# A change to a kernel

A Trainium2 kernel in raw Bass. Each change is traced through the code before it is run; then its result is given, and at the end why.

## The inputs

The reference program's inputs, by name, type and shape:

~~~text
x: float32 [1250, 512]
src: int32 [40000]
dst: int32 [40000]
edge_type_4: int32 [40000]
L0_gnn_self_W: float32 [512, 512]
L0_gnn_self_b: float32 [512]
L0_gnn_rel_W: float32 [4, 512, 512]
L0_gnn_rel_b: float32 [4, 512]
L0_gnn_ln1_w: float32 [512]
L0_gnn_ln1_b: float32 [512]
L0_gnn_W1: float32 [512, 1024]
L0_gnn_b1: float32 [1024]
L0_gnn_W2: float32 [1024, 512]
L0_gnn_b2: float32 [512]
L0_gnn_ln2_w: float32 [512]
L0_gnn_ln2_b: float32 [512]
L0_mix_Wq: float32 [512, 512]
L0_mix_bq: float32 [512]
L0_mix_Wk: float32 [512, 512]
L0_mix_bk: float32 [512]
L0_mix_Wv: float32 [512, 512]
L0_mix_bv: float32 [512]
L0_mix_Wp: float32 [512, 512]
L0_mix_bp: float32 [512]
L0_ffn_w_gate: float32 [1408, 512]
L0_ffn_w_up: float32 [1408, 512]
L0_ffn_w_down: float32 [512, 1408]
~~~

## The kernel

This version passes the check below. Parts that the changes do not touch are left out, as marked.

~~~python
from contextlib import ExitStack
import numpy as np
import concourse.bass as bass
from concourse import mybir
F32, F32R, F16, I32 = mybir.dt.float32, mybir.dt.float32r, mybir.dt.float16, mybir.dt.int32
ALU, ACT, AX = mybir.AluOpType, mybir.ActivationFunctionType, mybir.AxisListType
EPS = 1e-5
N, D, E, R, HEADS = 1250, 512, 40000, 4, 8
P = 128
T, NT = 10, 125
C = D // P
DH = D // HEADS
FF1, FFN = 2 * D, 1408
K1, KF = FF1 // P, FFN // P
GROUPS_PER_TILE, GW = 4, 32
G = T * GROUPS_PER_TILE
ETILES = (E + P - 1) // P
EB = (ETILES + P - 1) // P
ROUND, HALF = 10, 5
KEY = 2048
NO_DST = 4095.0
XSCALE = 1024.0
CH = [(0, 418), (418, 834), (834, 1250)]
CHW = 418
def program(nc, a, out):
    x, src, dst, typ = a["x"], a["src"], a["dst"], a["edge_type_4"]
    xg = nc.dram_tensor("xn_parts", (N, 2 * D), F16).ap()
    top = ExitStack()
    with top:
        def sem(name):
            return top.enter_context(nc.semaphore(name))
        def tensors(stack):
            return lambda name, shape, dt=F32: stack.enter_context(nc.sbuf_tensor(name, shape, dt))
        bank = [top.enter_context(nc.psum_tensor(f"bank{i}", [P, 512], F32)) for i in range(8)]
        sb = tensors(top)
        ident = sb("ident", [P, P])
        epsc = sb("epsc", [P, 1])
        bmask = sb("bmask", [P, P])
        st = ExitStack()
        sb = tensors(st)
        ctxbd = sb("ctxbd", [P, 4, P])
        ksumbd = sb("ksumbd", [P, 4, P])
        st.close()
        sb = tensors(top)
        wrawP = [sb(f"wrawP{s}", [P, C * P]) for s in range(2)]
        pair = sb("pair", [P, 2, P])
        b1c = sb("b1c", [P, K1])
        lnst = sb("lnst", [NT, T, 6])
        lnst4 = sb("lnst4", [NT, T, C, 6])
        lnmv = sb("lnmv", [NT, T, 2])
        lnsd = sb("lnsd", [NT, T])
        lnrs = sb("lnrs", [NT, T])
        lnsh = sb("lnsh", [NT, T])
        st = ExitStack()
        sb = tensors(st)
        wrawA = [sb(f"wrawA{s}", [P, K1 * P]) for s in range(2)]
        tmpA = [sb(f"tmpA{s}", [P, CHW]) for s in range(2)]
        at = sb("at", [P, CHW])
        b2 = sb("b2", [NT, D])
        st.close()
        sb = tensors(top)
        yx = sb("yx", [NT, T, D])
        qs = sb("qs", [P, 5, KF])
        low = ExitStack()
        sb = tensors(low)
        xn = sb("xn", [NT, T, D])
        qT = sb("qT", [P, C, N])
        st = ExitStack()
        sb = tensors(st)
# ... lines 70 to 88 left out
        sb = tensors(st)
        ST = sb("ST", [P, C, R, P])
# ... lines 91 to 116 left out
        A = sb("A", [P, 4, GW])
# ... lines 118 to 131 left out
        sb = tensors(st)
# ... lines 133 to 135 left out
        sb = tensors(up)
# ... lines 137 to 142 left out
        sb = tensors(st)
        bcast2 = {n: sb("c_" + n, [NT, D]) for n in ("ln2_w", "ln2_b", "bp")}
# ... lines 145 to 147 left out
        sb = tensors(st)
# ... lines 149 to 151 left out
        sb = tensors(up)
# ... lines 153 to 163 left out
        sb = tensors(st)
# ... lines 165 to 171 left out
        N_CONSTS = 9
        QSTEPS = 8
        N_BOUND = 5 + 4 * EB
        s = {}
        def S(name):
            if name not in s:
                s[name] = sem(name)
            return s[name]
        xg_stored = [S("xg_stored0"), S("xg_stored1")]
        gathered = [S(f"gathered{k}") for k in range(ROUND)]
        PER_TILE = dict(
# ... lines 183 to 187 left out
        def cur(name, i, k=1):
            return PER_TILE[name] * (i + 1) + k
        def prev(name, i):
            return PER_TILE[name] * (i + 1)
        def start_credit(eng, names):
            for n in names:
                eng.sem_inc(S(n), PER_TILE[n])
        def transposes(dst_bank, src_of, n, rows, cols, width):
            for c in range(n):
                last = nc.tensor.transpose(dst_bank[0:cols, c * width:c * width + rows], src_of(c), ident[0:rows, 0:rows])
            return last
        def bview(b, n, w):
            return b[:, 0:n * w].rearrange("p (c w) -> p c w", c=n)
        TS, QK, SPS, AGG, CTX = bank[1], (bank[2], bank[3]), bank[4], bank[5], (bank[6], bank[7])
        TP = bank[0]
        SUMT = (TS, bank[3], TS, TS)
        CNT = bank[0][:, 504:505]
        DEG = bank[0][0:NT, 506:508]
        MARK = bank[0][:, 508:509]
        CREDIT = 4
        PASS_COUNTS = dict(loaded=0) | {k: CREDIT for k in ("whi", "wlo", "mm", "wT", "quant", "outT", "backT", "backed", "used")}
        class Pass:
            def __init__(self, name, U, K, src, raw, h, l, act, mode, q=None, outT=None):
                self.name, self.U, self.K, self.src, self.raw, self.h, self.l = name, U, K, src, raw, h, l
                self.act, self.mode, self.q, self.outT = act, mode, q, outT
# ... lines 213 to 224 left out
            def s(self, what, slot):
                return S(f"{self.name}_loaded{slot}" if what == "loaded" else f"pass_{what}{slot}")
            def cur(self, what, u, k=None):
                m = self.per[what]
                return u * m + (self.base[what] + (m if k is None else k))
            def prev(self, what, u):
                return u * self.per[what] + self.base[what]
        w1_src = lambda u, sl: a["L0_gnn_W1"].rearrange("(c p) f -> p c f", p=P)[:, :, bass.ds((2 * u + sl) * P, P)]
        w2_src = lambda u, sl: a["L0_gnn_W2"].rearrange("(c p) f -> p c f", p=P)[:, :, bass.ds((2 * u + sl) * P, P)]
        wp_src = lambda u, sl: a["L0_mix_Wp"][bass.ds((2 * u + sl) * P, P), :]
        gu_src = lambda u, sl: a[("L0_ffn_w_gate", "L0_ffn_w_up")[sl]][bass.ds(u * P, P), :]
        wd_src = lambda u, sl: a["L0_ffn_w_down"][bass.ds((2 * u + sl) * P, P), :]
        W1 = Pass("w1", 4, C, w1_src, wrawA, whA, wlA, (x1h, x1l), "gelu")
        W2 = Pass("w2", 2, K1, w2_src, wrawA, whA, wlA, (gh, gl), "w2", outT=outTA)
        WP = Pass("wp", 2, C, wp_src, wrawP, whA, wlA, (x1h, x1l), "mix", outT=outTA)
        GU = Pass("gu", KF, C, gu_src, wrawF, whF, wlF, (nh, nl), "gateup", q=wqF)
        WD = Pass("wd", 2, KF, wd_src, wrawD, whD, wlD, (hh, hl), "down", q=wqD, outT=outTD)
        TB = (bank[6], bank[7])
        XB = bank[3:6]
        MB = ((bank[0], bank[1], bank[2]), (bank[3], bank[4], bank[5]))
        PLO_W1 = 2 + 3 * 2 * W1.U
        LN2_HALF = T // 2
        ATTN_AT = [(0, 1), (1, 0), (1, 2)]
        def quant_at(p, u, sl, k):
            tiles_before = 2 * (p.base["quant"] - CREDIT)
            return u * (2 * QSTEPS) + ((tiles_before + sl + 1) * QSTEPS + k)
        def f32(v):
            return v.bitcast(F32)
        def pass_credit(eng, whats):
            for w in whats:
                for sl in range(2):
                    eng.sem_inc(S(f"pass_{w}{sl}"), CREDIT)
        CHAIN = [(p, u, sl) for p in (W2, WP) for u in range(p.U) for sl in range(2)]
        DOWN = [(WD, u, sl) for u in range(WD.U) for sl in range(2)]
        BACK = [(0, 4), (4, 8), (8, 10)]
        def tb_of(p, sl, ci):
            return (sl * len(p.chunks) + ci) % 2
        block = top.enter_context(nc.Block())
        @block.sync
        def _(sp):
            xv = x.rearrange("(t p) f -> p t f", p=NT)
            sp.dma_start(xn[0:112, :, :], xv[0:112, :, :]).then_inc(S("x_loaded"), 16)
            sp.dma_start(xn[112:NT, :, :], xv[112:NT, :, :]).then_inc(S("x_loaded"), 16)
            sp.wait_ge(S("epad"), 1)
            full = (EB - 1) * P
# ... lines 270 to 285 left out
            sp.dma_start(selfW[:, :, :], a["L0_gnn_self_W"].rearrange("(c p) f -> p c f", p=P)).then_inc(S("selfW_loaded"), 16)
            sp.dma_start(b1c[:, :], a["L0_gnn_b1"].rearrange("(c p) -> p c", p=P), allow_slow_non_contiguous=True).then_inc(S("biases_loaded"), 16)
            sp.wait_ge(S("wT_ps"), 3 * C)
            sp.wait_ge(S("bound_int"), 1)
# ... lines 290 to 294 left out
            def load(p, u, sl):
                sp.wait_ge(p.s(p.raw_free, sl), p.prev(p.raw_free, u))
                dst_ap = p.raw[sl][:, 0:p.K * P]
                if not p.transposed:
                    dst_ap = dst_ap.rearrange("p (k f) -> p k f", k=p.K)
                sp.dma_start(dst_ap, p.src(u, sl)).then_inc(p.s("loaded", sl), 16)
            def load_pass(p):
                with sp.Fori(0, p.U) as u:
                    for sl in range(2):
                        load(p, u, sl)
            def row(v):
                return a[v].rearrange("(o f) -> o f", o=1).broadcast_to([NT, D])
            sp.dma_start(b2[:, :], row("L0_gnn_b2")).then_inc(S("b2_loaded"), 16)
            load_pass(W1)
            load_pass(W2)
            sp.wait_ge(S("pair_ready"), W1.U)
            load_pass(WP)
            for sl in range(2):
                sp.wait_ge(W2.s("wlo", sl), W2.cur("wlo", W2.U - 1))
            sp.dma_start(yx[0:112, :, :], xv[0:112, :, :]).then_inc(S("x_again"), 16)
            sp.dma_start(yx[112:NT, :, :], xv[112:NT, :, :]).then_inc(S("x_again"), 16)
            for sl in range(2):
                sp.wait_ge(W2.s("mm", sl), W2.cur("mm", W2.U - 1))
            for n in bcast2:
                sp.dma_start(bcast2[n][:, :], row("L0_mix_bp" if n == "bp" else "L0_gnn_" + n)).then_inc(S("bias2_loaded"), 16)
            load_pass(GU)
            load(WD, 0, 0)
            for sl in range(2):
                sp.wait_ge(GU.s("mm", sl), GU.cur("mm", GU.U - 1))
            load(WD, 0, 1)
            for u in range(1, WD.U):
# ... lines 326 to 328 left out
            for o in range(2 * WD.U):
                sp.wait_ge(WD.s("backed", o % 2), WD.cur("backed", o // 2))
                sp.dma_start(ov[0:112, :, o * P:(o + 1) * P], yx[0:112, :, o * P:(o + 1) * P]).then_inc(S("out_stored"), 16)
                sp.dma_start(ov[112:NT, :, o * P:(o + 1) * P], yx[112:NT, :, o * P:(o + 1) * P]).then_inc(S("out_stored"), 16)
            sp.wait_ge(S("out_stored"), 16 * 4 * WD.U)
        @block.gpsimd
        def _(pool):
# ... lines 336 to 338 left out
            nc.gpsimd.memset(bmask[:, :], 0.0).then_inc(S("consts_mem"), 1)
            pool.wait_ge(S("consts_mem"), 2)
            nc.gpsimd.affine_select(out=ident[:, :], in_=ident[:, :], compare_op=ALU.not_equal, fill=1.0, base=0,
                                    pattern=[[-1, P]], channel_multiplier=1).then_inc(S("consts_iota"), 1)
# ... lines 343 to 346 left out
            nc.gpsimd.iota(gmi[:, :, :], pattern=[[-1, 4], [0, GW]], base=0, channel_multiplier=1).then_inc(S("consts_iota"), 1)
            pool.wait_ge(S("bound_int"), 1)
            pool.wait_ge(S("edge_out"), 2)
            for k in range(2):
                pool.wait_ge(xg_stored[k], 16 * T // 2)
            n = pool.alloc_register("gather_round")
            pool.reg_mov(n, 0)
            with pool.Fori(0, G) as g:
                lo = pool.value_load(bounds[0:1, bass.ds(g, 1)], min_val=0, max_val=ETILES)
                hi = pool.value_load(bounds[0:1, bass.ds(g + (G + 1), 1)], min_val=0, max_val=ETILES)
                with pool.Fori(lo, hi, ROUND) as tb:
                    m = pool.snap(n, min_val=0, max_val=G * 33)
                    for h in range(2):
                        pool.wait_ge(S("slots_used"), m * ROUND + HALF * (h + 1))
                        nc.gpsimd.tensor_copy(idx[:, h, :], srcT[:, bass.ds(tb + HALF * h, HALF)]).then_inc(S("idx_ready"), 1)
                        pool.wait_ge(S("idx_ready"), m * 2 + (h + 1))
                        pool.sem_inc(S("pool_passed"), 1)
                        for k in range(HALF):
                            slot = HALF * h + k
                            nc.gpsimd.indirect_dma_start(
                                out=ring[:, slot, :], out_offset=None, in_=xg[:, :],
                                in_offset=bass.IndirectOffsetOnAxis(ap=idx[:, h, k:k + 1], axis=0)).then_inc(gathered[slot], 16)
                    pool.reg_add(n, n, 1)
            G_ = nc.gpsimd
            pool.wait_ge(S("b2_loaded"), 16)
            pool.wait_ge(S("x1c_ps"), T)
            for t in range(T):
                G_.tensor_tensor(xn[:, t, :], xn[:, t, :], b2[:, :], ALU.add).then_inc(S("b2_added"), 1)
            with pool.Fori(0, W1.U) as u:
                for sl in range(2):
                    for ch, (n0, n1) in enumerate(CH):
                        g = (bass.ds(2 * u + sl, 1), slice(n0, n1))
                        pool.wait_ge(S("phi"), 6 * u + (3 * sl + ch + 1))
                        G_.tensor_tensor(gl[:, g[0], g[1]].rearrange("p o n -> p (o n)"), tmpA[(3 * sl + ch) % 2][:, 0:n1 - n0],
                                         f32(gh[:, g[0], g[1]]).rearrange("p o n -> p (o n)"), ALU.subtract).then_inc(S("plo"), 1)
            for pr in range(C):
                pool.wait_ge(S("attn_hi"), pr + 1)
                G_.tensor_tensor(x1l[:, pr, :], qT[:, pr, :], f32(x1h[:, pr, :]), ALU.subtract).then_inc(S("attn_lo"), 1)
            pool.wait_ge(S("bias2_loaded"), 48)
            G_.tensor_tensor(bcast2["bp"][:, :], bcast2["bp"][:, :], bcast2["ln2_b"][:, :], ALU.add).then_inc(S("bias_sum"), 1)
            pool.wait_ge(S("bias_sum"), 1)
            def quantised(p, u, sl):
                pool.wait_ge(S("quant_step"), quant_at(p, u, sl, QSTEPS))
                w, wq = p.raw[sl][:, 0:p.K * P], p.q[sl][:, 0:p.K * P]
                G_.tensor_tensor(wq, wq, w, ALU.add).then_inc(p.s("quant", sl), 1)
            def ln2_affine(t0, t1_):
                for t in range(t0, t1_):
                    pool.wait_ge(S("ln2_rows"), t + 1)
                    G_.tensor_tensor(xn[:, t, :], xn[:, t, :], bcast2["ln2_w"][:, :], ALU.mult).then_inc(S("ln2_scaled"), 1)
                    pool.wait_ge(S("ln2_scaled"), t + 1)
                    G_.tensor_tensor(xn[:, t, :], xn[:, t, :], bcast2["bp"][:, :], ALU.add).then_inc(S("ln2_ready"), 1)
            ln2_affine(0, LN2_HALF)
            quantised(GU, 0, 0)
            ln2_affine(LN2_HALF, T)
            quantised(GU, 0, 1)
            def gateup(u, last):
                if not last:
                    quantised(GU, u + 1, 0)
                    quantised(GU, u + 1, 1)
                else:
                    quantised(WD, 0, 0)
                for ch, (n0, n1) in enumerate(CH):
                    pool.wait_ge(S("sil"), 3 * u + (ch + 1))
                    G_.tensor_tensor(hl[:, bass.ds(u, 1), n0:n1].rearrange("p o n -> p (o n)"), sg[ch][:, 0:n1 - n0],
                                     f32(hh[:, bass.ds(u, 1), n0:n1]).rearrange("p o n -> p (o n)"), ALU.subtract).then_inc(S("plo"), 1)
            with pool.Fori(0, GU.U - 1) as u:
                gateup(u, False)
            gateup(GU.U - 1, True)
            quantised(WD, 0, 1)
# ... lines 416 to 419 left out
        def _(act):
            start_credit(act, ["xs_ready", "xT_ready", "q_exp", "k_exp", "qT_saved", "S_saved", "ST_saved", "sd_ready"])
            pass_credit(act, ["whi", "outT", "used"])
            act.wait_ge(S("ln0_stats"), T + 1)
            nc.scalar.activation(lnsd[:, :], lnmv[:, :, 1], ACT.Sqrt, bias=epsc[0:NT, 0:1]).then_inc(S("ln0_sd"), 1)
            def save_w(n, c):
                act.wait_ge(S("wT_ps"), n * C + c + 1)
                nc.scalar.copy(wqkv[:, c, n, :], bank[(n * C + c) % 4][:, :]).then_inc(S("wT_saved"), 1)
# ... lines 428 to 430 left out
            for t in range(T):
                act.wait_ge(S("xn_rows"), t + 1)
                if t >= 2:
                    act.wait_ge(xg_stored[t % 2], 16 * (t // 2))
                nc.scalar.activation(xgst[:, t % 2, 0:D], xn[:, t, :], ACT.Identity, scale=XSCALE).then_inc(S("xhi_ready"), 1)
            for c in range(C):
                save_w(2, c)
            def copy_rows(t):
                nc.scalar.copy(xs[:, :], xn[:, bass.ds(t, 1), :].rearrange("p o f -> p (o f)")).then_inc(S("xs_ready"), 1)
            def tail_sd(i):
                act.wait_ge(S("var_ready"), cur("var_ready", i))
                nc.scalar.activation(sd[:, :], mv[:, 1:2], ACT.Sqrt, bias=epsc[0:NT, 0:1]).then_inc(S("sd_ready"), 1)
            def tile(i, first):
                def save_S(j):
                    act.wait_ge(S("group_done"), cur("group_done", i, j + 1))
                    if j == 0:
                        act.wait_ge(S("cnt_ready"), prev("cnt_ready", i))
                    nc.scalar.copy(cntb[:, j:j + 1], CNT).then_inc(S("S_saved"), 1)
                    nc.scalar.activation(S_sb[:, j % 2, :], SPS[:, :], ACT.Copy, scale=1.0 / XSCALE).then_inc(S("S_saved"), 1)
                def save_ST(j):
                    act.wait_ge(S("ST_ps"), cur("ST_ps", i, j + 1))
                    nc.scalar.copy(ST[:, :, :, GW * j:GW * (j + 1)],
                                   SUMT[j][:, :].rearrange("p (c t d) -> p c t d", c=C, t=R)).then_inc(S("ST_saved"), 1)
                save_S(0)
                save_S(1)
                act.wait_ge(S("xnT_ps"), cur("xnT_ps", i))
                act.wait_ge(S("self_ps"), prev("self_ps", i))
                nc.scalar.copy(xT[:, :, :], bview(TP, C, NT)).then_inc(S("xT_ready"), 1)
                if not first:
# ... lines 460 to 483 left out
            def weights_hi(p, u, sl):
                for ci, (k0, k1) in enumerate(p.chunks):
                    if p.transposed:
                        act.wait_ge(p.s("wT", sl), p.cur("wT", u, ci + 1))
                        source = TB[tb_of(p, sl, ci)][:, 0:(k1 - k0) * P]
                    else:
                        act.wait_ge(p.s("loaded", sl), p.cur("loaded", u))
                        source = p.raw[sl][:, 0:p.K * P]
                    if ci == 0:
                        act.wait_ge(p.s("mm", sl), p.prev("mm", u))
                    nc.scalar.copy(p.h[sl][:, k0 * P:k1 * P], source).then_inc(p.s("whi", sl), 1)
            def results(p, u, sl):
                for ch, (n0, n1) in enumerate(CH):
                    w = n1 - n0
                    if p.mode == "gelu":
                        act.wait_ge(p.s("mm", sl), p.cur("mm", u, ch + 1))
                        b = (3 * sl + ch) % 2
                        act.wait_ge(S("plo"), 6 * u + 3 * sl + ch + 1 )
                        act.sem_inc(S("act_passed"), 1)
                        nc.scalar.activation(tmpA[b][:, 0:w], MB[sl][ch][:, 0:w], ACT.Gelu,
                                             bias=b1c[:, bass.ds(2 * u + sl, 1)]).then_inc(p.s("used", sl), 1)
                        act.wait_ge(p.s("used", sl), p.cur("used", u, ch + 1))
                        nc.scalar.copy(gh[:, bass.ds(2 * u + sl, 1), n0:n1].rearrange("p o n -> p (o n)"), tmpA[b][:, 0:w]).then_inc(S("phi"), 1)
                    elif p.mode == "gateup":
                        if sl == 0:
                            act.wait_ge(p.s("mm", 0), p.cur("mm", u, ch + 1))
                            act.wait_ge(S("plo"), 3 * u + (PLO_W1 - 2 + ch))
                            nc.scalar.activation(sg[ch][:, 0:w], MB[0][ch][:, 0:w], ACT.Silu).then_inc(p.s("used", 0), 1)
                        else:
                            act.wait_ge(p.s("used", 1), p.cur("used", u, ch + 1))
                            nc.scalar.copy(hh[:, bass.ds(u, 1), n0:n1].rearrange("p o n -> p (o n)"), sg[ch][:, 0:w]).then_inc(S("sil"), 1)
                    else:
                        act.wait_ge(p.s("mm", sl), p.cur("mm", u, ch + 1))
                        if ch == 0:
                            if sl == 0:
                                act.wait_ge(p.s("backT", 1), p.prev("backT", u))
                            else:
                                act.wait_ge(p.s("backT", 0), p.cur("backT", u))
                        nc.scalar.copy(p.outT[:, n0:n1], MB[sl][ch][:, 0:w]).then_inc(p.s("outT", sl), 1)
            def no_work(p, u, sl):
                pass
            def run(p, following, behind=None):
                def body(u, last):
                    weights_hi(p, u, 1)
                    results(p, u, 0)
                    weights_hi(*(following if last else (p, u + 1, 0)))
                    results(p, u, 1)
                    if behind and not last:
                        behind(u + 1)
                with act.Fori(0, p.U - 1) as u:
                    body(u, False)
                body(p.U - 1, True)
            def chain(tiles, following=None, beside=no_work):
                for tile_, nxt in zip(tiles, tiles[1:] + [following]):
                    if nxt:
                        weights_hi(*nxt)
                    if tile_[0] is W2:
                        beside(*tile_)
                    results(*tile_)
                    if tile_[0] is WP:
                        beside(*tile_)
            def pair_operands(u):
                act.wait_ge(S("attn_ps"), 3 * u + 3)
                nc.scalar.copy(pair[:, 0, :], ksumbd[:, bass.ds(u, 1), :].rearrange("p o f -> p (o f)"))
                nc.scalar.copy(pair[:, 1, :], ctxbd[:, bass.ds(u, 1), :].rearrange("p o f -> p (o f)")).then_inc(S("pair_ready"), 1)
            def attention_hi(u, sl):
                if (u, sl) == (0, 0):
                    act.wait_ge(S("attn_full"), 3 * C + 1)
                    for k in range(2):
                        act.wait_ge(W1.s("mm", k), W1.cur("mm", W1.U - 1))
                nc.scalar.copy(x1h[:, 2 * u + sl, :], qT[:, 2 * u + sl, :]).then_inc(S("attn_hi"), 1)
            def ln2_rows(u, sl):
                if (u, sl) == (0, 0):
                    act.wait_ge(S("ln2_stats"), T)
                    nc.scalar.activation(lnsd[:, :], lnmv[:, :, 1], ACT.Sqrt, bias=epsc[0:NT, 0:1]).then_inc(S("ln2_sd"), 1)
                if u == 0:
                    act.wait_ge(S("ln2_shift"), 1)
                    for t in range(LN2_HALF * sl, LN2_HALF * (sl + 1)):
                        nc.scalar.activation(xn[:, t, :], xn[:, t, :], ACT.Identity, bias=lnsh[:, t:t + 1],
                                             scale=lnrs[:, t:t + 1]).then_inc(S("ln2_rows"), 1)
            def beside_chain(p, u, sl):
                (attention_hi if p is W2 else ln2_rows)(u, sl)
            pair_operands(0)
            weights_hi(W1, 0, 0)
            for t in range(T):
                act.wait_ge(S("x1c_ps"), t + 1)
                nc.scalar.copy(x1h[:, :, t * NT:(t + 1) * NT], bview(XB[t % 3], C, NT)).then_inc(S("x1c_hi"), 1)
            act.wait_ge(S("biases_loaded"), 16 * 11)
            run(W1, (W2, 0, 0), pair_operands)
            chain(CHAIN, (GU, 0, 0), beside_chain)
            act.wait_ge(S("ln3_stats"), T)
            nc.scalar.activation(lnsd[:, :], lnmv[:, :, 1], ACT.Sqrt, bias=epsc[0:NT, 0:1]).then_inc(S("ln3_sd"), 1)
            for t in range(T):
                act.wait_ge(S("n3c_ps"), t + 1)
                nc.scalar.copy(nh[:, :, t * NT:(t + 1) * NT], bview(XB[t % 3], C, NT)).then_inc(S("n3c_hi"), 1)
            run(GU, (WD, 0, 0))
            chain(DOWN)
        @block.tensor
        def _(pe):
            pe.sem_inc(S("attn_ps"), 3)
            start_credit(pe, ["xnT_ps", "q_ps", "k_ps", "v_ps", "self_ps", "qT_ps", "ctx_done", "group_done", "ST_ps", "rel_done"])
            pe.sem_inc(S("slots_used"), ROUND)
            pass_credit(pe, ["mm", "wT", "backT"])
            pe.wait_ge(S("consts_iota"), 1)
            def weights_T(n):
                pe.wait_ge(S(f"w{'qkv'[n]}_loaded"), 16)
                for c in range(C):
                    k = n * C + c
                    if k >= 4:
                        pe.wait_ge(S("wT_saved"), k - 3)
                    transposes(bank[k % 4], lambda b: wstage[:, n, b, c * P:(c + 1) * P], C, P, P, P).then_inc(S("wT_ps"), 1)
# ... lines 595 to 613 left out
            def relations(i, r0, r1):
                for r in range(r0, r1):
                    for c in range(C):
                        nc.tensor.matmul(AGG[0:NT, :], ST[:, c, r, 0:NT], relW[:, r * C + c, :], start=r + c == 0, stop=False)
            def relation_biases(i):
                pe.wait_ge(S("A_ready"), cur("A_ready", i))
                av = A[:, :, :].rearrange("p g d -> p (g d)")[:, 0:NT]
                nc.tensor.matmul(AGG[0:NT, :], av, relb[:, :], start=False, stop=True)
                nc.tensor.matmul(DEG, av, ones[:, :], start=True, stop=True, skip_group_check=True).then_inc(S("rel_done"), 1)
            def tile(i, first):
                def neighbours(j):
# ... lines 625 to 628 left out
                    if j == 0:
                        pe.wait_ge(S("qT_saved"), prev("qT_saved", i))
                    if j == 2:
                        pe.wait_ge(S("xT_ready"), cur("xT_ready", i))
# ... lines 633 to 649 left out
                def sums_T(j):
                    pe.wait_ge(S("S_saved"), 2 * (i * 4 + j) + 10)
                    transposes(SUMT[j], lambda c: S_sb[:, j % 2, c * P:(c + 1) * P], C, P, P, P).then_inc(S("ST_ps"), 1)
                def project(b, w, name):
                    for c in range(C):
                        last = nc.tensor.matmul(b[0:NT, :], xT[:, c, :], w(c), start=c == 0, stop=c == C - 1)
                    last.then_inc(S(name), 1)
# ... lines 657 to 704 left out
            def to_columns(name, ready, ch):
                t0 = 0 if ch == 0 else -(-CH[ch - 1][1] // NT)
                t1_ = -(-CH[ch][1] // NT)
                for t in range(t0, t1_):
                    ready(t)
                    if t >= 3:
                        pe.wait_ge(S(name + "_hi"), t - 2)
                        pe.wait_ge(S(name + "_lo"), t - 2)
                    transposes(XB[t % 3], lambda c: xn[:, t, c * P:(c + 1) * P], C, NT, P, NT).then_inc(S(name + "_ps"), 1)
                for part in ("_hi", "_lo"):
                    pe.wait_ge(S(name + part), t1_)
# ... lines 716 to 737 left out
            def attention(u, ch):
                n0, n1 = CH[ch]
                if ch == 0:
                    pe.wait_ge(S("pair_ready"), u + 1)
                pe.wait_ge(S("attn_nd"), 3 * u + (ch + 1))
                q = qT[:, bass.ds(u, 1), n0:n1].rearrange("p o n -> p (o n)")
                nc.tensor.matmul(TB[0][:, 0:n1 - n0], pair[:, 0, :], q, start=True, stop=True)
                nc.tensor.matmul(TB[1][:, 0:n1 - n0], pair[:, 1, :], q, start=True, stop=True).then_inc(S("attn_ps"), 1)
            def nothing(*_):
                pass
# ... lines 748 to 787 left out
            def run(p, following, before):
                def weights_at(*tile_):
                    return dict(after=lambda ch: weights_T2(*tile_, 0) if ch == 1 else None,
                                amid=lambda ch: weights_T2(*tile_, 1) if ch == 2 else None)
                def body(u, last, before=nothing):
                    products(p, u, 0, before, **weights_at(p, u, 1))
                    products(p, u, 1, **weights_at(*(following if last else (p, u + 1, 0))))
                body(0, False, before)
                with pe.Fori(1, p.U - 1) as u:
                    body(u, False)
                body(p.U - 1, True)
            def chain(tiles, before, following=None):
                for i, tile_ in enumerate(tiles):
                    last_tile = tiles[i - 1] if i else None
                    nxt = tiles[i + 1] if i + 1 < len(tiles) else following
                    def amid(ch):
                        if ch == 1 and last_tile:
                            back(*last_tile, 1, tile_)
                        if ch == 2 and nxt:
                            weights_T2(*nxt, 1, last_tile)
                    def after(ch):
                        if ch == 0 and last_tile:
                            back(*last_tile, 0, tile_)
                        if ch == 1 and nxt:
                            weights_T2(*nxt, 0, last_tile)
                    products(*tile_, before[tile_[0]] if tile_[1:] == (0, 0) else nothing, amid, after)
                for part in range(2):
                    back(*tiles[-1], part, following)
            def before_w1(ch):
                to_columns("x1c", x1_tile_ready, ch)
                if ch == 1:
                    pe.wait_ge(S("ctx_bd_ready"), 1)
            def x1_tile_ready(t):
                pe.wait_ge(S("x1_ready"), cur("x1_ready", t))
                if t == 2:
                    pe.wait_ge(S("y_ready"), cur("y_ready", T - 1))
            def before_w2(ch):
                pe.wait_ge(S("phi"), 3 * 2 * W1.U - 2 + ch)
                pe.wait_ge(S("plo"), PLO_W1 - 2 + ch)
            def before_wp(ch):
                if ch == 0:
                    pe.wait_ge(S("attn_hi"), C)
                    pe.wait_ge(S("attn_lo"), C)
            def before_gu(ch):
                to_columns("n3c", lambda t: pe.wait_ge(S("n3_rows"), t + 1), ch)
            def before_wd(ch):
                missing = 2 if ch == 0 else 0
                pe.wait_ge(S("sil"), 3 * GU.U - missing)
                pe.wait_ge(S("plo"), PLO_W1 + 3 * GU.U - missing)
# ... lines 837 to 844 left out
        def _(dve):
            V = nc.vector
# ... lines 847 to 857 left out
            def const(ins):
                ins.then_inc(S("consts_vec"), 1)
# ... lines 860 to 887 left out
            def bound(ins, wait=True):
                bv[0] += 1
                ins.then_inc(S("bound_val"), 1)
                if wait:
                    dve.wait_ge(S("bound_val"), bv[0])
# ... lines 893 to 946 left out
            def heads(v):
                return v[:, :].rearrange("p (h e) -> p h e", h=HEADS)
            def over(v):
                return v[:, :].rearrange("p (h o) -> p h o", o=1).broadcast_to([NT, HEADS, DH])
            def tail(i):
# ... lines 952 to 962 left out
                dve.wait_ge(S("sd_ready"), cur("sd_ready", i))
                V.reciprocal(rs[:, :], sd[:, :]).then_inc(S("tail_step"), 1)
                dve.wait_ge(S("tail_step"), cur("tail_step", i, 5))
                V.tensor_scalar(y1[:, :], y1[:, :], mv[:, 0:1], rs[:, 0:1], ALU.subtract, ALU.mult).then_inc(S("tail_step"), 1)
                dve.wait_ge(S("tail_step"), cur("tail_step", i, 6))
                V.tensor_tensor(y1[:, :], y1[:, :], bcast["ln1_w"][:, :], ALU.mult).then_inc(S("tail_step"), 1)
                dve.wait_ge(S("tail_step"), cur("tail_step", i, 7))
                V.tensor_tensor(xn[:, bass.ds(i, 1), :].rearrange("p o f -> p (o f)"), y1[:, :], bcast["ln1_b"][:, :],
                                ALU.add).then_inc(S("x1_ready"), 1)
            def tile(i, first):
                def shifted(b, name, z, mx, k):
                    dve.wait_ge(S(name + "_ps"), cur(name + "_ps", i))
                    V.tensor_tensor(z[:, :], b[0:NT, :], bcast["b" + name][:, :], ALU.add).then_inc(S(name + "_biased"), 1)
                    dve.wait_ge(S(name + "_biased"), cur(name + "_biased", i))
                    V.reduce_max(mx[:, :], heads(z), AX.X).then_inc(S("soft_step"), 1)
                    dve.wait_ge(S("soft_step"), cur("soft_step", i, k))
                    V.tensor_tensor(heads(z), heads(z), over(mx), ALU.subtract).then_inc(S(name + "_shift"), 1)
                def normed(name, z, sm, k):
                    dve.wait_ge(S(name + "_exp"), cur(name + "_exp", i))
                    V.reduce_sum(sm[:, :], heads(z), AX.X).then_inc(S("soft_step"), 1)
                    dve.wait_ge(S("soft_step"), cur("soft_step", i, k))
                    V.reciprocal(sm[:, :], sm[:, :]).then_inc(S("soft_step"), 1)
                    dve.wait_ge(S("soft_step"), cur("soft_step", i, k + 1))
                    V.tensor_tensor(heads(z), heads(z), over(sm), ALU.mult).then_inc(S(name + "_soft"), 1)
                onehots(i * 4 + 1)
                onehots(i * 4 + 2)
                if not first:
                    tail(i - 1)
                onehots(i * 4 + 3)
                dve.wait_ge(S("qT_ps"), prev("qT_ps", i))
                shifted(QK[0], "q", qf, mxq, 1)
                dve.wait_ge(S("ctx_done"), prev("ctx_done", i))
                shifted(QK[1], "k", kf, mxk, 2)
                normed("q", qf, smq, 3)
# ... lines 997 to 999 left out
                V.tensor_tensor(vf[:, :, 0:P], QK[0][0:NT, :].rearrange("p (a b) -> p a b", a=4),
                                bcast["bv"][:, :].rearrange("p (a b) -> p a b", a=4), ALU.add).then_inc(S("v_biased"), 1)
                dve.wait_ge(S("self_ps"), cur("self_ps", i))
                V.tensor_tensor(t1[:, :], QK[1][0:NT, :], bcast["self_b"][:, :], ALU.add).then_inc(S("self_added"), 1)
                dve.wait_ge(S("self_added"), cur("self_added", i))
                V.tensor_tensor(t1[:, :], t1[:, :], xn[:, bass.ds(i, 1), :].rearrange("p o f -> p (o f)"), ALU.add).then_inc(S("tail_step"), 1)
                dve.wait_ge(S("S_saved"), cur("S_saved", i, 8))
                V.transpose(cntT[:, :], cntb[:, :]).then_inc(S("cnt_ready"), 1)
                dve.wait_ge(S("cnt_ready"), cur("cnt_ready", i))
                V.tensor_tensor(A[:, :, :], gmask[:, :, :], cntT[:, :].rearrange("p (o d) -> p o d", o=1).broadcast_to([P, 4, GW]),
                                ALU.mult).then_inc(S("A_ready"), 1)
            tile(0, True)
            with dve.Fori(1, T) as i:
# ... lines 1013 to 1020 left out
            def columns_lo(name, hi, lo, t):
                dve.wait_ge(S(name + "_hi"), t + 1)
                nodes = slice(t * NT, (t + 1) * NT)
                V.tensor_tensor(lo[:, :, nodes], bview(XB[t % 3], C, NT), f32(hi[:, :, nodes]), ALU.subtract).then_inc(S(name + "_lo"), 1)
            def weights_lo(p, u, sl):
                for ci, (k0, k1) in enumerate(p.chunks):
                    dve.wait_ge(p.s("whi", sl), p.cur("whi", u, ci + 1))
                    source = TB[tb_of(p, sl, ci)][:, 0:(k1 - k0) * P] if p.transposed else p.raw[sl][:, 0:p.K * P]
                    V.tensor_tensor(p.l[sl][:, k0 * P:k1 * P], source, f32(p.h[sl][:, k0 * P:k1 * P]), ALU.subtract).then_inc(p.s("wlo", sl), 1)
            def quantise(p, u, sl):
                step = S("quant_step")
                at_step = lambda k: quant_at(p, u, sl, k)
                w, wq, K = p.raw[sl], p.q[sl], p.K
                groups = [(k, slice(k * P, (k + 1) * P)) for k in range(K)]
                dve.wait_ge(p.s("loaded", sl), p.cur("loaded", u))
                dve.wait_ge(p.s("wT", sl), p.prev("wT", u))
                dve.wait_ge(step, at_step(0))
                V.tensor_reduce(qs[:, 0, 0:K], w[:, 0:K * P].rearrange("p (k f) -> p k f", k=K), AX.X, ALU.add,
                                apply_absolute_value=True).then_inc(step, 1)
                dve.wait_ge(step, at_step(1))
                V.tensor_scalar(qs[:, 1, 0:K], qs[:, 0, 0:K], 1.0 / P, EPS, ALU.mult, ALU.add).then_inc(step, 1)
                dve.wait_ge(step, at_step(2))
                for n, m in enumerate((0.5, -0.5, -1.0)):
                    V.tensor_scalar(qs[:, 2 + n, 0:K], qs[:, 1, 0:K], m, None, ALU.mult).then_inc(step, 1)
                dve.wait_ge(step, at_step(5))
                for k, g in groups:
                    last = V.tensor_scalar(wq[:, g], w[:, g], qs[:, 2, k:k + 1], None, ALU.is_gt)
                last.then_inc(step, 1)
                dve.wait_ge(step, at_step(6))
                for k, g in groups:
                    last = V.scalar_tensor_tensor(wq[:, g], w[:, g], qs[:, 3, k:k + 1], wq[:, g], ALU.is_lt, ALU.subtract)
                last.then_inc(step, 1)
                dve.wait_ge(step, at_step(7))
                for k, g in groups:
                    last = V.scalar_tensor_tensor(wq[:, g], wq[:, g], qs[:, 4, k:k + 1], w[:, g], ALU.mult, ALU.subtract)
                last.then_inc(step, 1)
            def attention(u, ch):
                n0, n1 = CH[ch]
                w = n1 - n0
                dve.wait_ge(S("attn_ps"), 3 * u + (3 + ch + 1))
                dve.wait_ge(S("attn_full"), 3 * u + (ch + 1))
                V.reciprocal(at[:, 0:w], TB[0][:, 0:w]).then_inc(S("attn_rd"), 1)
                dve.wait_ge(S("attn_rd"), 3 * u + (ch + 1))
                V.tensor_tensor(at[:, 0:w], TB[1][:, 0:w], at[:, 0:w], ALU.mult).then_inc(S("attn_nd"), 1)
                dve.wait_ge(S("attn_nd"), 3 * u + (ch + 2))
                q = qT[:, bass.ds(u, 1), n0:n1].rearrange("p o n -> p (o n)")
                V.tensor_tensor(q, q, at[:, 0:n1 - n0], ALU.add).then_inc(S("attn_full"), 1)
            def results(p, u, sl):
                if p.mode == "gelu":
                    for ch in ((0,), (1, 2))[sl]:
                        attention(u, ch)
                elif p.mode == "gateup":
                    if sl == 0:
                        return
                    for ch, (n0, n1) in enumerate(CH):
                        w = n1 - n0
                        dve.wait_ge(p.s("used", 0), p.cur("used", u, ch + 1))
                        dve.wait_ge(p.s("mm", 1), p.cur("mm", u, ch + 1))
                        V.tensor_tensor(sg[ch][:, 0:w], MB[1][ch][:, 0:w], sg[ch][:, 0:w], ALU.mult).then_inc(p.s("used", 1), 1)
                else:
                    rows = xn if p.mode == "w2" else yx
                    for q, (t0, t1_) in enumerate(BACK):
                        dve.wait_ge(p.s("backT", sl), p.cur("backT", u, q + 1))
                        r = rows[:, t0:t1_, bass.ds((2 * u + sl) * P, P)]
                        V.tensor_tensor(r, r, TB[q % 2][0:NT, 0:(t1_ - t0) * P].rearrange("p (t f) -> p t f", f=P),
                                        ALU.add).then_inc(p.s("backed", sl), 1)
            def no_work(p, u, sl):
                pass
            def run(p, following):
                def body(u, last):
                    if p.q:
                        quantise(*(following if last else (p, u + 1, 0)))
                    weights_lo(p, u, 1)
                    results(p, u, 0)
                    if p.q and not last:
                        quantise(p, u + 1, 1)
                    weights_lo(*(following if last else (p, u + 1, 0)))
                    results(p, u, 1)
                with dve.Fori(0, p.U - 1) as u:
                    body(u, False)
                body(p.U - 1, True)
            def chain(tiles, following=None, ahead=no_work, beside=no_work):
                for tile_, nxt in zip(tiles, tiles[1:] + [following]):
                    if nxt:
                        weights_lo(*nxt)
                    ahead(*tile_)
                    results(*tile_)
                    beside(*tile_)
            lc = [0]
            def step(ins, wait=False):
                lc[0] += 1
                ins.then_inc(S("ln2_step"), 1)
                if wait:
                    dve.wait_ge(S("ln2_step"), lc[0])
            def add_ln2(t0, t1_):
                for t in range(t0, t1_):
                    dve.wait_ge(S("ln2_ready"), t + 1)
                    V.tensor_tensor(yx[:, t, :], yx[:, t, :], xn[:, t, :], ALU.add).then_inc(S("ln2_done"), 1)
            def chunk_stats(p, u, sl, rows):
                c = 2 * u + sl
                dve.wait_ge(p.s("backed", sl), p.cur("backed", u))
                for t in range(T):
                    step(V.bn_stats(lnst4[:, t, c, :], rows[:, t, c * P:(c + 1) * P]), c == C - 1 and t == T - 1)
            def aggregate(name):
                for t in range(T):
                    V.bn_aggr(lnmv[:, t, :], lnst4[:, t, :, :]).then_inc(S(name), 1)
            def beside_wp(u, sl):
                if (u, sl) == (0, 0):
                    dve.wait_ge(S("ln2_sd"), 1)
                    step(V.reciprocal(lnrs[:, :], lnsd[:, :]), True)
                    V.scalar_tensor_tensor(lnsh[:, :], lnmv[:, :, 0], -1.0, lnrs[:, :], ALU.mult, ALU.mult).then_inc(S("ln2_shift"), 1)
                    quantise(GU, 0, 0)
                elif (u, sl) == (0, 1):
                    quantise(GU, 0, 1)
                elif (u, sl) == (1, 0):
                    for k in range(2):
                        dve.wait_ge(WP.s("backed", k), WP.cur("backed", 1 - k))
                    add_ln2(0, T)
                    dve.wait_ge(S("ln2_done"), T)
                    for c in range(C - 1):
                        chunk_stats(WP, c // 2, c % 2, yx)
                else:
                    chunk_stats(WP, u, sl, yx)
            def beside_chain(p, u, sl):
                if p is WP:
                    beside_wp(u, sl)
                    return
                chunk_stats(W2, u, sl, xn)
                if (u, sl) == (W2.U - 1, 1):
                    aggregate("ln2_stats")
                    dve.wait_ge(S("x_again"), 32)
            dve.wait_ge(S("x1_ready"), cur("x1_ready", T - 1))
            weights_lo(W1, 0, 0)
            for t in range(T):
                columns_lo("x1c", x1h, x1l, t)
            run(W1, (W2, 0, 0))
            dve.wait_ge(S("b2_added"), T)
            chain(CHAIN, (GU, 0, 0), beside=beside_chain)
            aggregate("ln3_stats")
            dve.wait_ge(S("ln3_sd"), 1)
            step(V.reciprocal(lnrs[:, :], lnsd[:, :]), True)
            def n3_rows(t):
                V.tensor_scalar(xn[:, t, :], yx[:, t, :], lnmv[:, t, 0:1], lnrs[:, t:t + 1],
                                ALU.subtract, ALU.mult).then_inc(S("n3_rows"), 1)
            for t in range(3):
                n3_rows(t)
            for t in range(T):
                if t + 3 < T:
                    n3_rows(t + 3)
                columns_lo("n3c", nh, nl, t)
            run(GU, (WD, 0, 0))
            for sl in range(2):
                dve.wait_ge(GU.s("mm", sl), GU.cur("mm", GU.U - 1))
            quantise(WD, 0, 1)
            chain(DOWN, ahead=lambda p, u, sl: quantise(p, u + 1, sl) if u + 1 < p.U else None)
INPUTS = ("x", "src", "dst", "edge_type_4", "L0_gnn_self_W", "L0_gnn_self_b", "L0_gnn_rel_W", "L0_gnn_rel_b", "L0_gnn_ln1_w",
# ... lines 1177 to 1179 left out
def kernel(**inputs):
# ... lines 1181 to 1184 left out
    for name in INPUTS:
        v = np.ascontiguousarray(inputs[name])
        arrays[name] = v
        aps[name] = nc.dram_tensor(name, v.shape, mybir.dt.from_np(v.dtype), kind="ExternalInput").ap()
    out = nc.dram_tensor("out", (N, D), F32, kind="ExternalOutput").ap()
# ... lines 1190 to 1193 left out
~~~

## The check

Each version is built for the chip and then run in the instruction-level simulator with its race detector on. The run must end, and the outputs must be finite and agree with the reference within bounds. A version can fail by a data race, a semaphore race, a deadlock, NaN or inf, wrong values, a read of memory that it has not written, or a refusal by the build. The simulator fills memory that was never written with NaN and refuses most reads of bytes that still belong to an earlier tile.

## Change 1, to the kernel above

~~~diff
--- before.py
+++ after.py
@@ -50,7 +50,6 @@
         lnmv = sb("lnmv", [NT, T, 2])
         lnsd = sb("lnsd", [NT, T])
         lnrs = sb("lnrs", [NT, T])
-        lnsh = sb("lnsh", [NT, T])
         st = ExitStack()
         sb = tensors(st)
         wrawA = [sb(f"wrawA{s}", [P, K1 * P]) for s in range(2)]
@@ -243,7 +242,6 @@
         XB = bank[3:6]
         MB = ((bank[0], bank[1], bank[2]), (bank[3], bank[4], bank[5]))
         PLO_W1 = 2 + 3 * 2 * W1.U
-        LN2_HALF = T // 2
         ATTN_AT = [(0, 1), (1, 0), (1, 2)]
         def quant_at(p, u, sl, k):
             tiles_before = 2 * (p.base["quant"] - CREDIT)
@@ -368,10 +366,6 @@
                                 in_offset=bass.IndirectOffsetOnAxis(ap=idx[:, h, k:k + 1], axis=0)).then_inc(gathered[slot], 16)
                     pool.reg_add(n, n, 1)
             G_ = nc.gpsimd
-            pool.wait_ge(S("b2_loaded"), 16)
-            pool.wait_ge(S("x1c_ps"), T)
-            for t in range(T):
-                G_.tensor_tensor(xn[:, t, :], xn[:, t, :], b2[:, :], ALU.add).then_inc(S("b2_added"), 1)
             with pool.Fori(0, W1.U) as u:
                 for sl in range(2):
                     for ch, (n0, n1) in enumerate(CH):
@@ -379,6 +373,10 @@
                         pool.wait_ge(S("phi"), 6 * u + (3 * sl + ch + 1))
                         G_.tensor_tensor(gl[:, g[0], g[1]].rearrange("p o n -> p (o n)"), tmpA[(3 * sl + ch) % 2][:, 0:n1 - n0],
                                          f32(gh[:, g[0], g[1]]).rearrange("p o n -> p (o n)"), ALU.subtract).then_inc(S("plo"), 1)
+            pool.wait_ge(S("b2_loaded"), 16)
+            pool.wait_ge(S("x1c_ps"), T)
+            for t in range(T):
+                G_.tensor_tensor(xn[:, t, :], xn[:, t, :], b2[:, :], ALU.add).then_inc(S("b2_added"), 1)
             for pr in range(C):
                 pool.wait_ge(S("attn_hi"), pr + 1)
                 G_.tensor_tensor(x1l[:, pr, :], qT[:, pr, :], f32(x1h[:, pr, :]), ALU.subtract).then_inc(S("attn_lo"), 1)
@@ -389,15 +387,10 @@
                 pool.wait_ge(S("quant_step"), quant_at(p, u, sl, QSTEPS))
                 w, wq = p.raw[sl][:, 0:p.K * P], p.q[sl][:, 0:p.K * P]
                 G_.tensor_tensor(wq, wq, w, ALU.add).then_inc(p.s("quant", sl), 1)
-            def ln2_affine(t0, t1_):
-                for t in range(t0, t1_):
-                    pool.wait_ge(S("ln2_rows"), t + 1)
-                    G_.tensor_tensor(xn[:, t, :], xn[:, t, :], bcast2["ln2_w"][:, :], ALU.mult).then_inc(S("ln2_scaled"), 1)
-                    pool.wait_ge(S("ln2_scaled"), t + 1)
-                    G_.tensor_tensor(xn[:, t, :], xn[:, t, :], bcast2["bp"][:, :], ALU.add).then_inc(S("ln2_ready"), 1)
-            ln2_affine(0, LN2_HALF)
+            for t in range(T):
+                pool.wait_ge(S("ln2_scaled"), t + 1)
+                G_.tensor_tensor(xn[:, t, :], xn[:, t, :], bcast2["bp"][:, :], ALU.add).then_inc(S("ln2_ready"), 1)
             quantised(GU, 0, 0)
-            ln2_affine(LN2_HALF, T)
             quantised(GU, 0, 1)
             def gateup(u, last):
                 if not last:
@@ -533,15 +526,13 @@
                 with act.Fori(0, p.U - 1) as u:
                     body(u, False)
                 body(p.U - 1, True)
-            def chain(tiles, following=None, beside=no_work):
+            def chain(tiles, following=None, ahead=no_work, beside=no_work):
                 for tile_, nxt in zip(tiles, tiles[1:] + [following]):
                     if nxt:
                         weights_hi(*nxt)
-                    if tile_[0] is W2:
-                        beside(*tile_)
+                    ahead(*tile_)
                     results(*tile_)
-                    if tile_[0] is WP:
-                        beside(*tile_)
+                    beside(*tile_)
             def pair_operands(u):
                 act.wait_ge(S("attn_ps"), 3 * u + 3)
                 nc.scalar.copy(pair[:, 0, :], ksumbd[:, bass.ds(u, 1), :].rearrange("p o f -> p (o f)"))
@@ -552,17 +543,17 @@
                     for k in range(2):
                         act.wait_ge(W1.s("mm", k), W1.cur("mm", W1.U - 1))
                 nc.scalar.copy(x1h[:, 2 * u + sl, :], qT[:, 2 * u + sl, :]).then_inc(S("attn_hi"), 1)
-            def ln2_rows(u, sl):
-                if (u, sl) == (0, 0):
+            def ahead_chain(p, u, sl):
+                if p is W2:
+                    attention_hi(u, sl)
+                elif (u, sl) == (0, 0):
                     act.wait_ge(S("ln2_stats"), T)
                     nc.scalar.activation(lnsd[:, :], lnmv[:, :, 1], ACT.Sqrt, bias=epsc[0:NT, 0:1]).then_inc(S("ln2_sd"), 1)
-                if u == 0:
-                    act.wait_ge(S("ln2_shift"), 1)
-                    for t in range(LN2_HALF * sl, LN2_HALF * (sl + 1)):
-                        nc.scalar.activation(xn[:, t, :], xn[:, t, :], ACT.Identity, bias=lnsh[:, t:t + 1],
-                                             scale=lnrs[:, t:t + 1]).then_inc(S("ln2_rows"), 1)
             def beside_chain(p, u, sl):
-                (attention_hi if p is W2 else ln2_rows)(u, sl)
+                if p is WP and (u, sl) == (0, 0):
+                    act.wait_ge(S("ln2_rs"), 1)
+                    for t in range(T):
+                        nc.scalar.activation(xn[:, t, :], xn[:, t, :], ACT.Copy, scale=lnrs[:, t:t + 1]).then_inc(S("ln2_scaled"), 1)
             pair_operands(0)
             weights_hi(W1, 0, 0)
             for t in range(T):
@@ -570,7 +561,7 @@
                 nc.scalar.copy(x1h[:, :, t * NT:(t + 1) * NT], bview(XB[t % 3], C, NT)).then_inc(S("x1c_hi"), 1)
             act.wait_ge(S("biases_loaded"), 16 * 11)
             run(W1, (W2, 0, 0), pair_operands)
-            chain(CHAIN, (GU, 0, 0), beside_chain)
+            chain(CHAIN, (GU, 0, 0), ahead_chain, beside_chain)
             act.wait_ge(S("ln3_stats"), T)
             nc.scalar.activation(lnsd[:, :], lnmv[:, :, 1], ACT.Sqrt, bias=epsc[0:NT, 0:1]).then_inc(S("ln3_sd"), 1)
             for t in range(T):
@@ -1124,38 +1115,41 @@
             def aggregate(name):
                 for t in range(T):
                     V.bn_aggr(lnmv[:, t, :], lnst4[:, t, :, :]).then_inc(S(name), 1)
-            def beside_wp(u, sl):
-                if (u, sl) == (0, 0):
+            def ahead_chain(p, u, sl):
+                if p is WP and (u, sl) == (0, 0):
+                    dve.wait_ge(S("bias2_loaded"), 48)
+                    for t in range(T):
+                        V.scalar_tensor_tensor(xn[:, t, :], xn[:, t, :], lnmv[:, t, 0:1], bcast2["ln2_w"][:, :],
+                                               ALU.subtract, ALU.mult).then_inc(S("ln2_weighted"), 1)
                     dve.wait_ge(S("ln2_sd"), 1)
-                    step(V.reciprocal(lnrs[:, :], lnsd[:, :]), True)
-                    V.scalar_tensor_tensor(lnsh[:, :], lnmv[:, :, 0], -1.0, lnrs[:, :], ALU.mult, ALU.mult).then_inc(S("ln2_shift"), 1)
+                    dve.wait_ge(S("ln2_weighted"), T)
+                    V.reciprocal(lnrs[:, :], lnsd[:, :]).then_inc(S("ln2_rs"), 1)
+                    dve.wait_ge(S("x_again"), 32)
+            def beside_chain(p, u, sl):
+                if p is W2:
+                    chunk_stats(W2, u, sl, xn)
+                    if (u, sl) == (W2.U - 1, 1):
+                        aggregate("ln2_stats")
+                elif (u, sl) == (0, 0):
                     quantise(GU, 0, 0)
+                    quantise(GU, 0, 1)
                 elif (u, sl) == (0, 1):
-                    quantise(GU, 0, 1)
-                elif (u, sl) == (1, 0):
                     for k in range(2):
-                        dve.wait_ge(WP.s("backed", k), WP.cur("backed", 1 - k))
+                        dve.wait_ge(WP.s("backed", k), WP.cur("backed", 0))
                     add_ln2(0, T)
                     dve.wait_ge(S("ln2_done"), T)
+                elif (u, sl) == (1, 0):
                     for c in range(C - 1):
                         chunk_stats(WP, c // 2, c % 2, yx)
                 else:
                     chunk_stats(WP, u, sl, yx)
-            def beside_chain(p, u, sl):
-                if p is WP:
-                    beside_wp(u, sl)
-                    return
-                chunk_stats(W2, u, sl, xn)
-                if (u, sl) == (W2.U - 1, 1):
-                    aggregate("ln2_stats")
-                    dve.wait_ge(S("x_again"), 32)
             dve.wait_ge(S("x1_ready"), cur("x1_ready", T - 1))
             weights_lo(W1, 0, 0)
             for t in range(T):
                 columns_lo("x1c", x1h, x1l, t)
             run(W1, (W2, 0, 0))
             dve.wait_ge(S("b2_added"), T)
-            chain(CHAIN, (GU, 0, 0), beside=beside_chain)
+            chain(CHAIN, (GU, 0, 0), ahead_chain, beside_chain)
             aggregate("ln3_stats")
             dve.wait_ge(S("ln3_sd"), 1)
             step(V.reciprocal(lnrs[:, :], lnsd[:, :]), True)
~~~

### Trace

1. Hunks in order.
- `lnsh` is dropped: 40 bytes per partition.
- `LN2_HALF` is dropped.
- GpSimd: the `b2` add into `xn` moves behind the W1 `plo` loop.
- GpSimd: `ln2_affine` (multiply, then add, gated by `ln2_rows`) becomes one add of `bcast2["bp"]` per tile, gated by `ln2_scaled`. Both `quantised(GU, 0, ·)` calls now follow it.
- ScalarE: `chain` gains `ahead`. The LN2 square root moves ahead of `results(WP,0,0)`. An `ACT.Copy` with `scale=lnrs` replaces the Identity activation and increments `ln2_scaled`.
- VectorE: an `ahead_chain` at (WP,0,0) runs ten `scalar_tensor_tensor` on `xn` with `lnmv` and `ln2_w`, increments `ln2_weighted`, then does the reciprocal into `lnrs` with `ln2_rs`. The `x_again` wait moves behind it. GU quantising and `add_ln2` move between tiles.

2. `lnsh` and addresses. Is any other use left? Its writer and its reader are both removed. `wrawA`, `tmpA`, `at`, `b2` and their successors `yx`, `qs` all start at the same stack point, so they shift together. Nothing in the printed lines depends on the absolute address.

3. `b2` is read later now. Can the second load of x overwrite `b2` too early? `yx` takes 10*512*4 = 20480 bytes from the address of `wrawA[0]`. That group is 8192 + 3344 + 1672 + 2048 = 15256 bytes, so `b2` lies under `yx`. SP loads `yx` only after `W2.cur("wlo", W2.U - 1)` on both slots. For slot 1 that is VectorE's `weights_lo(W2,1,1)`, which comes after `dve.wait_ge(S("b2_added"), T)`. The reads of `b2` are therefore finished first. The `tmpA` reads precede the `b2` adds on GpSimd's path and are also guarded by `before_w2`'s `plo` waits.

4. Does the moved add block anyone? VectorE waits for `b2_added` 10 only after `run(W1, ...)`. GpSimd's `plo` loop waits on `phi`, and ScalarE's gelu waits on `plo`; neither needs `b2_added`. `x1c_ps` reaches 10 before W1 products finish. No cycle follows.

5. ScalarE ahead of (WP,0,0): `act.wait_ge(S("ln2_stats"), T)` now comes before `results(WP,0,0)`. Who gives the ten increments? VectorE's `aggregate("ln2_stats")` after `results(W2,1,1)`, which needs `backT` of (W2,1,1). TensorE does that back-transpose from `outT` of (W2,1,1), already stored by ScalarE, inside `products(WP,0,0)`. The bodies of `back`, `products` and `weights_T2` are left out. The `weights_hi(WP,0,1)` that already stood first needs `weights_T2` of that same product step, so no printed dependence on `results(WP,0,0)` appears.

6. VectorE and ScalarE handshake: VectorE waits `ln2_sd` 1 (ScalarE ahead), ScalarE's `beside` waits `ln2_rs` 1 (VectorE ahead), GpSimd waits `ln2_scaled` t+1, and VectorE at (WP,0,1) waits `ln2_ready` 1 to 10. Each is earlier in its producer's order than anything waiting back. SP's `bias2_loaded` needs W2 `mm` and the WP loads, whose slots TensorE frees. It ends.

7. Values: old, (x·rs − mean·rs)·w + (bp + ln2_b). New, ((x − mean)·w)·rs + (bp + ln2_b). These are equal up to rounding. `bcast2["bp"]` is summed by GpSimd itself with `bias_sum` waited. `ln2_w` is only read by VectorE, after `bias2_loaded` 48 = 3*16.

8. Operand legality: the `Copy` activation takes scale as a [125,1] pointer. The Trainium skill's "ScalarE activation tables" says bias and scale may be immediates or per-partition pointers whichever table is read, and that Copy has its own operand handling. Some doubt about the builder remains. `scalar_tensor_tensor` with a [P,1] scalar and two SBUF tensors starting at partition 0 is legal.

9. Now the new reads of `lnmv`. The writer is `V.bn_aggr(lnmv[:, t, :], lnst4[:, t, :, :]).then_inc(S(name), 1)`, ten times, at the end of tile (W2,1,1). The new reader is `V.scalar_tensor_tensor(xn[:, t, :], xn[:, t, :], lnmv[:, t, 0:1], ...)` in the ahead of (WP,0,0). Which wait on VectorE between them covers completion of `bn_aggr`? In the old code the first reader on VectorE stood behind `dve.wait_ge(S("ln2_sd"), 1)`, and ScalarE raised that after `ln2_stats` 10. In the new code that wait follows the ten reads.

10. Waits between writer and reader, in order. First, `weights_lo(WP,0,1)` waits `whi` of slot 1. ScalarE issues that copy before its `ahead`, so before its `ln2_stats` wait; it depends on `wT` and `mm`. Second, `bias2_loaded` 48: SP's path holds the WP loads, W2 `wlo`, and W2 `mm`. W2 `wlo` for (1,1) was incremented in tile (W2,1,0), before `bn_aggr`. W2 `mm` comes from TensorE. No printed wait observes `ln2_stats`, or a VectorE increment later than `bn_aggr`.

11. Could an indirect edge exist? SP's `load(WP,1,1)` waits on `raw_free`, set in the left-out `__init__`. WP loads unrearranged rows, which TensorE transposes, and `weights_lo` reads `TB` rather than `raw`, so the natural release is `wT`. A release by `wlo` of (WP,0,1) would give an edge, but nothing printed suggests it. TensorE's transposes for (WP,0,1) can depend on `backed` of (W2,1,1), and that was incremented before `bn_aggr`.

12. Does VectorE program order suffice? The Trainium skill's "VectorE: DVE Perf Modes" says the DRAIN does not make a same-engine read-after-write safe, naming a [P,1] statistic used as a scalar. It adds that one intervening op removes the stale read as measured. Here subtraction ops of `weights_lo` and other tiles' ops do intervene, so the bytes are probably fresh. The ordering that a race detector looks for is still missing. The rest of this queue waits even on distant own results, such as `WP.s("backed", k)` before `add_ln2` and `backed` in `chunk_stats`.

13. `xn` itself: the `backed` waits of `chunk_stats` cover the in-place adds, and the last `bn_stats` is waited through `ln2_step`. The write by `scalar_tensor_tensor` is safe, and `ln2_weighted` 10 precedes `ln2_rs`, which covers ScalarE.

14. `yx`: at (WP,0,1) both slots' `backed` cur 0 are waited before `add_ln2`, then `ln2_done` 10 before `results(WP,1,0)`. At (1,0) and (1,1) each `chunk_stats` has its `backed` wait. The `x_again` wait still precedes the first `yx` add. `quantise(GU,0,1)` earlier waits `loaded`, and the `quant_step` order is unchanged. These close.

15. Weighing: the handshake, aliasing and arithmetic hold. The one open access is VectorE's read of `lnmv[:, t, 0:1]` after its own `bn_aggr` with no completion wait between, on every schedule. Values would likely be right, so wrong numbers rank lower, and a build refusal of the Copy scale is a small possibility. The forecast is a data race reported on `lnmv`, with some room for a hidden edge through `raw_free`.

Verdict before the run: it fails with a data race (chance of passing: 27 in 100).

### Result

The version failed with a data race.

~~~text
RaceCondition: Single-core race (core 0)
READ(lnmv) without proper synchronization with prior op WRITE(lnmv) which is DVE instruction #587, but this READ is only synchronized with DVE instructions through #586.
Prior Instruction I-5352 : DVE BNStatsAggregate wait:S[ln2_step]>=40 out=[dt.float32@lnmv_set:[[20, 125], [1, 2]]] in=[dt.float32@lnst4_set:[[240, 125], [1, 24]]]  update:S[ln2_stats]++1
Current Instruction I-5365 : DVE TensorScalarPtr wait:S[bias2_loaded]>=48 out=[dt.float32@xn_set:[[5120, 125], [1, 512]]] in=[dt.float32@xn_set:[[5120, 125], [1, 512]], dt.float32@lnmv_set:[[20, 125], [1, 1]], dt.float32@c_ln2_w_set:[[512, 125], [1, 512]]] op0=AluOpType.subtract reverse0=False op1=AluOpType.mult reverse1=False apply_transpose=False is_tensor_scalar_addr=False is_scalar_tensor_tensor=True is_tensor_tensor_scan=False negate_second_output=False  update:S[ln2_weighted]++1
~~~

## Trying a fix

Steps 9 and 10 found this. WRITE(lnmv), DVE #587, is the `bn_aggr` carrying `ln2_step` >= 40; READ(lnmv), I-5365, waits only `bias2_loaded` >= 48 and is covered through #586. A VectorE wait for all ten `ln2_stats` increments before the loop supplies the missing edge.

~~~diff
--- before.py
+++ after.py
@@ -1119,4 +1119,5 @@
                 if p is WP and (u, sl) == (0, 0):
                     dve.wait_ge(S("bias2_loaded"), 48)
+                    dve.wait_ge(S("ln2_stats"), T)
                     for t in range(T):
                         V.scalar_tensor_tensor(xn[:, t, :], xn[:, t, :], lnmv[:, t, 0:1], bcast2["ln2_w"][:, :],
~~~

Only the ten `bn_aggr` of `aggregate("ln2_stats")` raise `ln2_stats`, so a count of T means that every row of `lnmv` is written before the first subtraction. The producers precede the wait in the same queue and depend on nothing after it, so no deadlock is added. The later readers of `lnmv` and `lnrs` stand behind `ln2_stats`, `ln2_rs`, `ln3_stats`, `ln3_sd` or, for the last reads of `lnrs`, `ln2_step`. The remaining risk is a second fault, hidden so far, in the moved GU quantising or left-out aliasing. Chance of passing: 88 in 100.

The patched version deadlocked.

~~~text
DeadlockException: Deadlock detected!
simulate(): machine quiescent with 6 timeline(s) still parked — deadlock:
  Core 0: DVE waits for PE, PE waits for DVE.
  The program has branches, so an instruction said to be still to come may never run.
  Core 0: DVE is stuck at I-5413 (EventSemaphore, just before kernel.py:1029): pass_wT1 (Sem137) is 5 and must be >= 6. PE I-3209 (Matmult, kernel.py:196) would add 1, but comes 42 instructions after I-3161, where PE is stuck; 9 more instructions would add to it.
  Core 0: PE is stuck at I-3161 (EventSemaphore, just before kernel.py:752): pass_wlo0 (Sem128) is 11 and must be >= 12. DVE I-5437 (TensorTensor, kernel.py:1020) would add 1, but comes 18 instructions after I-5413, where DVE is stuck; 8 more instructions would add to it.
[cut]
~~~

### A second try, on top of the first

The race on `lnmv` is gone; a deadlock that it hid now shows. VectorE needs `pass_wT1` >= 6 but sees 5: likely the wait `p.prev("wT", u)` of `quantise(GU, 0, 1)`, where the credit of 4 and one transpose each for (WP,0,1) and (WP,1,1) make 6. TensorE stands at `pass_wlo0` >= 12, which is the credit of 4 plus 4 of W1, 2 of W2 and 2 of WP, hence the result of `weights_lo(WP,1,0)`. VectorE issues that only at the start of tile (WP,0,1). Change 1 moved `quantise(GU, 0, 1)` into the beside of (WP,0,0), ahead of it. While it keeps this wait, the quantising has to follow that `weights_lo`; the beside of (WP,0,1) is its old place, and the early `add_ln2` stays. The last lines of the message are cut.

~~~diff
--- before.py
+++ after.py
@@ -1134,6 +1134,6 @@
                 elif (u, sl) == (0, 0):
                     quantise(GU, 0, 0)
+                elif (u, sl) == (0, 1):
                     quantise(GU, 0, 1)
-                elif (u, sl) == (0, 1):
                     for k in range(2):
                         dve.wait_ge(WP.s("backed", k), WP.cur("backed", 0))
~~~

At the new place VectorE has issued `weights_lo(WP,1,0)` and `results(WP,0,1)`, so TensorE can go on to the transpose of (WP,1,1), and `pass_wT1` can reach 6. The order of the `quant_step` counts is unchanged, and GpSimd still takes slot 0 before slot 1. `add_ln2` then waits on adds that GpSimd makes before any `quantised`. What remains is a race in code that the stopped run never reached, likely around `yx` or a left-out alias. Chance of passing: 86 in 100.

The patched version passed the check.

The pass confirms both edits together: the `ln2_stats` wait orders the `lnmv` reads, and `quantise(GU, 0, 1)` in the beside of (WP,0,1) lets the run end; the patched version was not run on a chip. This cures both faults. It gives up one part of change 1, the early slot-1 quantising, and keeps the early `add_ln2`. The second try's split of 12 rests on left-out lines too, though only that of 6 is marked likely.

## Why change 1 failed

Two rules decide. First, as the message and the code show, queue order on VectorE does not count as completion: a read of its own earlier result needs a wait that covers that write, or an explicit drain. In the original kernel `dve.wait_ge(S("ln2_sd"), 1)` also gave this cover for `lnmv`, because ScalarE raised it only after `ln2_stats` had reached T.

Second, an engine's wait stops everything behind it in its queue, so no increment on which the awaited one depends may stand there. The original kept `quantise(GU, 0, 1)` in the beside of (WP,0,1), behind `weights_lo(WP,1,0)`, which protected it.

On a chip (not run) damage from the race is unlikely; the deadlock's cycle of waits would stop a chip too. The Trainium skill's "VectorE: DVE Perf Modes" measured stale [P,1] scalars between consecutive ops, and says one intervening DVE op removes them. Here later `bn_aggr` and `weights_lo` ops intervene for every tile. That is a measurement, and the page still denies that the DRAIN makes such a read safe.

The trace in hindsight. Steps 9 and 10 decided the race and hold. Step 11 left room for an edge through `raw_free`, resting on the left-out `__init__`; the message shows that no such edge covers the write.

A second fault was missed. Step 6 ends with "It ends", and step 14 with "These close", but the deadlock contradicts both. Step 14 weighed the `loaded` wait and the `quant_step` order of `quantise(GU,0,1)`, and passed over its wait `p.prev("wT", u)`. The lead was printed: the move put that call ahead of `weights_lo(WP,1,0)`.

Step 8's doubt over the pointer scale on Copy is settled as far as the check goes, and the arithmetic of step 7 is borne out: the patched version keeps those lines and passes.

To carry over. When a read is moved ahead of a wait, check whether that wait was also the only proof that an earlier write of the same bytes, even one by the same engine, had completed. When a helper is moved earlier in a queue, list every wait inside it, and check that nothing which the awaited increments need is issued by the same queue after the new place.
